# Rotary angle tables in the sessions stage: range reduction divided between VectorE and GpSimd

A Trainium2 kernel in raw Bass, reviewed for correctness before it was run.

## The reference

~~~python
import numpy as np
import jax
import jax.numpy as jnp
def _softmax(x, axis=-1):
    return jax.nn.softmax(x, axis=axis)
def _gelu(x):
    return jax.nn.gelu(x, approximate=True)
def _silu(x):
    return jax.nn.silu(x)
def _sigmoid(x):
    return jax.nn.sigmoid(x)
def _layernorm(x, axis=-1, eps=1e-05):
    m = jnp.mean(x, axis=axis, keepdims=True)
    v = jnp.var(x, axis=axis, keepdims=True)
    return (x - m) / jnp.sqrt(v + eps)
def _scatter_add(tgt, idx, src, axis=0):
    return tgt.at[idx].add(src)
def _segment_sum(src, seg, n):
    return jax.ops.segment_sum(src, seg, n)
kernel_name = 'mk_adaln_ffn_d2_seqx_r8_b31419'
def setup_inputs(seed: int=0):
    np.random.seed(seed)
    _w = jnp.asarray
    def _rec_inputs():
        import jax
        import jax.numpy as jnp
        _rk = jax.random.key(seed)
        x = 0.0001734 + 0.8201 * jax.random.normal(jax.random.fold_in(_rk, 1), (64, 32, 512), jnp.float32)
        _lenS = 32 - jax.random.randint(jax.random.fold_in(_rk, 7), (64,), 0, max(1, 32 // 4) + 1, jnp.int32)
        _lenS2 = 32 - jax.random.randint(jax.random.fold_in(_rk, 8), (64,), 0, max(1, 32 // 4) + 1, jnp.int32)
        itok_B_0_7 = jax.random.randint(jax.random.fold_in(_rk, 11), (64,), 0, 8, jnp.int32)
        itok_B_2182_4065 = jax.random.randint(jax.random.fold_in(_rk, 13), (64,), 2182, 4066, jnp.int32)
        itok_Bx16_0_63 = jax.random.randint(jax.random.fold_in(_rk, 14), (64, 16), 0, 64, jnp.int32)
        itok_B_207_1644 = jax.random.randint(jax.random.fold_in(_rk, 15), (64,), 207, 1645, jnp.int32)
        return (x, itok_B_0_7, itok_B_2182_4065, itok_Bx16_0_63, itok_B_207_1644, _lenS)
    x, itok_B_0_7, itok_B_2182_4065, itok_Bx16_0_63, itok_B_207_1644, _lenS = _rec_inputs()
    def _L0_cond_setup():
        import jax, jax.numpy as jnp
        import numpy as np
        SESSION_CHANNELS = [128, 160, 192, 224, 240, 248, 252, 32]
        N_SESS = len(SESSION_CHANNELS)
        B, MAX_C, MAX_T = (16, 32, 512)
        HID, N_SRC = (64, 32)
        key = jax.random.key(seed)
        ks = jax.random.split(key, 7)
        session_ids = jax.random.randint(ks[0], (B,), 0, N_SESS)
        chan_table = jnp.asarray(SESSION_CHANNELS)
        channel_counts = chan_table[session_ids]
        seq_lens = jax.random.randint(ks[1], (B,), MAX_T // 2, MAX_T + 1)
        x = jax.random.normal(ks[2], (B, MAX_C, MAX_T), jnp.float32)
        cmask = (jnp.arange(MAX_C)[None, :] < channel_counts[:, None]).astype(x.dtype)
        tmask = (jnp.arange(MAX_T)[None, :] < seq_lens[:, None]).astype(x.dtype)
        x = x * cmask[:, :, None] * tmask[:, None, :]
        lim1 = 1.0 / np.sqrt(MAX_C)
        W_sess = jax.random.uniform(ks[3], (N_SESS, MAX_C, HID), jnp.float32, -lim1, lim1)
        b_sess = jax.random.uniform(ks[4], (N_SESS, HID), jnp.float32, -lim1, lim1)
        lim2 = 1.0 / np.sqrt(HID)
        W2 = jax.random.uniform(ks[5], (HID, N_SRC), jnp.float32, -lim2, lim2)
        b2 = jax.random.uniform(ks[6], (N_SRC,), jnp.float32, -lim2, lim2)
        return dict(x=x, session_ids=session_ids, channel_counts=channel_counts, seq_lens=seq_lens, W_sess=W_sess, b_sess=b_sess, W2=W2, b2=b2)
    _L0_cond_all = _L0_cond_setup()
    _L0_cond_in = {k: v for k, v in _L0_cond_all.items() if k in ('W_sess', 'b_sess', 'W2', 'b2')}
    del _L0_cond_all
    def _L0_ffn_setup():
        import jax, jax.numpy as jnp
        import numpy as np
        import math
        E, DK, R = (8, 32, 16)
        SCALING = 16.0 / 16.0
        key = jax.random.key(seed)
        ks = jax.random.split(key, 7)
        Bt, S, Din, Dout = (4, 256, 512, 512)
        x = jax.random.normal(ks[0], (Bt, S, Din), jnp.float32)
        W = jax.random.normal(ks[1], (Dout, Din), jnp.float32) * 0.02
        b = jnp.zeros((Dout,), jnp.float32)
        Wq = jax.random.normal(ks[2], (E * DK, Din), jnp.float32) * 0.02
        Wk = jax.random.normal(ks[3], (E * DK, Din), jnp.float32) * 0.02
        A = jax.random.normal(ks[4], (E, R, Din), jnp.float32) * 0.02
        Bm = jax.random.normal(ks[5], (E, Dout, R), jnp.float32) * 0.02
        return {'x': x, 'W': W, 'b': b, 'Wq': Wq, 'Wk': Wk, 'A': A, 'Bm': Bm}
    _L0_ffn_all = _L0_ffn_setup()
    _L0_ffn_in = {k: v for k, v in _L0_ffn_all.items() if k in ('W', 'b', 'Wq', 'Wk', 'A', 'Bm')}
    del _L0_ffn_all
    def _L1_cond_setup():
        import jax, jax.numpy as jnp
        import numpy as np
        B, S, HID = (4, 128, 512)
        D, HQ, HK = (128, 32, 8)
        PAGES, PSIZE, NPP = (64, 32, 16)
        THETA = 10000.0
        EPS = 1e-06
        SCALE = 1.0 / float(np.sqrt(D))
        def _rmsnorm(t, w):
            var = jnp.mean(t * t, axis=-1, keepdims=True)
            return t * jax.lax.rsqrt(var + EPS) * w
        def _rope(t, pos):
            inv_freq = 1.0 / THETA ** (jnp.arange(0, D, 2, dtype=jnp.float32) / D)
            freqs = pos[..., None].astype(jnp.float32) * inv_freq
            cos = jnp.cos(freqs)[:, :, None, :]
            sin = jnp.sin(freqs)[:, :, None, :]
            t1, t2 = (t[..., :D // 2], t[..., D // 2:])
            return jnp.concatenate([t1 * cos - t2 * sin, t2 * cos + t1 * sin], axis=-1)
        key = jax.random.key(seed)
        ks = jax.random.split(key, 10)
        x = jax.random.normal(ks[0], (B, S, HID), jnp.float32)
        Wq = jax.random.normal(ks[1], (HQ * D, HID), jnp.float32) * 0.02
        Wk = jax.random.normal(ks[2], (HK * D, HID), jnp.float32) * 0.02
        Wv = jax.random.normal(ks[3], (HK * D, HID), jnp.float32) * 0.02
        Wo = jax.random.normal(ks[4], (HID, HQ * D), jnp.float32) * 0.02
        q_norm_w = jax.random.uniform(ks[5], (D,), jnp.float32)
        k_norm_w = jax.random.uniform(ks[6], (D,), jnp.float32)
        k_cache = jax.random.normal(ks[7], (PAGES, PSIZE, HK, D), jnp.float32)
        v_cache = jax.random.normal(ks[8], (PAGES, PSIZE, HK, D), jnp.float32)
        block_table = jnp.arange(B * NPP, dtype=jnp.int32).reshape(B, NPP)
        cache_seqlens = jax.random.randint(ks[9], (B,), 0, 475).astype(jnp.int32)
        return dict(x=x, Wq=Wq, Wk=Wk, Wv=Wv, Wo=Wo, q_norm_w=q_norm_w, k_norm_w=k_norm_w, k_cache=k_cache, v_cache=v_cache, block_table=block_table, cache_seqlens=cache_seqlens)
    _L1_cond_all = _L1_cond_setup()
    _L1_cond_in = {k: v for k, v in _L1_cond_all.items() if k in ('Wq', 'Wk', 'Wv', 'Wo', 'q_norm_w', 'k_norm_w', 'k_cache', 'v_cache')}
    del _L1_cond_all
    def _L1_ffn_setup():
        import jax, jax.numpy as jnp
        import numpy as np
        @jax.custom_vjp
        def ste_sign(w):
            return jnp.sign(w)
        def _ste_fwd(w):
            return (jnp.sign(w), w)
        def _ste_bwd(w, g):
            mask = ((w > -1) & (w < 1)).astype(g.dtype)
            return (g * mask,)
        ste_sign.defvjp(_ste_fwd, _ste_bwd)
        key = jax.random.key(seed)
        k = jax.random.split(key, 6)
        B, S, H, O, E = (4, 256, 512, 512, 8)
        return {'x': jax.random.normal(k[0], (B, S, H), dtype=jnp.float32), 'weight': jax.random.normal(k[1], (O, H), dtype=jnp.float32) * 0.02, 'bias': jax.random.normal(k[2], (O,), dtype=jnp.float32) * 0.02, 'gate_w': jax.random.normal(k[3], (E, H), dtype=jnp.float32) * 0.02, 'in_channel_scale': jax.random.normal(k[4], (E, H), dtype=jnp.float32), 'out_channel_scale': jax.random.normal(k[5], (E, O), dtype=jnp.float32)}
    _L1_ffn_all = _L1_ffn_setup()
    _L1_ffn_in = {k: v for k, v in _L1_ffn_all.items() if k in ('weight', 'bias', 'gate_w', 'in_channel_scale', 'out_channel_scale')}
    del _L1_ffn_all
    return {'x': x, 'itok_B_0_7': itok_B_0_7, 'itok_B_2182_4065': itok_B_2182_4065, 'itok_Bx16_0_63': itok_Bx16_0_63, 'itok_B_207_1644': itok_B_207_1644, '_lenS': _lenS, 'L0_cond_W_sess': _L0_cond_in['W_sess'], 'L0_cond_b_sess': _L0_cond_in['b_sess'], 'L0_cond_W2': _L0_cond_in['W2'], 'L0_cond_b2': _L0_cond_in['b2'], 'L0_ffn_W': _L0_ffn_in['W'], 'L0_ffn_b': _L0_ffn_in['b'], 'L0_ffn_Wq': _L0_ffn_in['Wq'], 'L0_ffn_Wk': _L0_ffn_in['Wk'], 'L0_ffn_A': _L0_ffn_in['A'], 'L0_ffn_Bm': _L0_ffn_in['Bm'], 'L1_cond_Wq': _L1_cond_in['Wq'], 'L1_cond_Wk': _L1_cond_in['Wk'], 'L1_cond_Wv': _L1_cond_in['Wv'], 'L1_cond_Wo': _L1_cond_in['Wo'], 'L1_cond_q_norm_w': _L1_cond_in['q_norm_w'], 'L1_cond_k_norm_w': _L1_cond_in['k_norm_w'], 'L1_cond_k_cache': _L1_cond_in['k_cache'], 'L1_cond_v_cache': _L1_cond_in['v_cache'], 'L1_ffn_weight': _L1_ffn_in['weight'], 'L1_ffn_bias': _L1_ffn_in['bias'], 'L1_ffn_gate_w': _L1_ffn_in['gate_w'], 'L1_ffn_in_channel_scale': _L1_ffn_in['in_channel_scale'], 'L1_ffn_out_channel_scale': _L1_ffn_in['out_channel_scale']}
def reference(x, itok_B_0_7, itok_B_2182_4065, itok_Bx16_0_63, itok_B_207_1644, _lenS, L0_cond_W_sess, L0_cond_b_sess, L0_cond_W2, L0_cond_b2, L0_ffn_W, L0_ffn_b, L0_ffn_Wq, L0_ffn_Wk, L0_ffn_A, L0_ffn_Bm, L1_cond_Wq, L1_cond_Wk, L1_cond_Wv, L1_cond_Wo, L1_cond_q_norm_w, L1_cond_k_norm_w, L1_cond_k_cache, L1_cond_v_cache, L1_ffn_weight, L1_ffn_bias, L1_ffn_gate_w, L1_ffn_in_channel_scale, L1_ffn_out_channel_scale):
    import jax
    import jax.numpy as jnp
    def _L0_cond_ref(x, session_ids, channel_counts, seq_lens, W_sess, b_sess, W2, b2):
        import jax, jax.numpy as jnp
        import numpy as np
        SESSION_CHANNELS = [128, 160, 192, 224, 240, 248, 252, 32]
        N_SESS = len(SESSION_CHANNELS)
        B, MAX_C, MAX_T = (16, 32, 512)
        HID, N_SRC = (64, 32)
        cmask = (jnp.arange(x.shape[1])[None, :] < channel_counts[:, None]).astype(x.dtype)
        xm = x * cmask[:, :, None]
        W = W_sess[session_ids]
        b = b_sess[session_ids]
        h = jnp.einsum('bct,bch->bht', xm, W) + b[:, :, None]
        h = jax.nn.gelu(h, approximate=False)
        out = jnp.einsum('bht,hs->bst', h, W2) + b2[None, :, None]
        tmask = (jnp.arange(x.shape[2])[None, :] < seq_lens[:, None]).astype(x.dtype)
        return out * tmask[:, None, :]
    def _L0_ffn_ref(x, W, b, Wq, Wk, A, Bm):
        import jax, jax.numpy as jnp
        import numpy as np
        import math
        E, DK, R = (8, 32, 16)
        SCALING = 16.0 / 16.0
        Bt, S, Din = x.shape
        result = jnp.einsum('bsi,oi->bso', x, W) + b
        q = jnp.einsum('bsi,ni->bsn', x, Wq).reshape(Bt, S, E, DK)
        k = jnp.einsum('bsi,ni->bsn', x, Wk).reshape(Bt, S, E, DK)
        scores = jnp.einsum('bsed,bsed->bse', q, k) / math.sqrt(DK)
        w = jax.nn.softmax(scores, axis=-1)
        h = jnp.einsum('bsi,eri->bser', x, A)
        combined = jnp.einsum('bse,bser,eor->bso', w, h, Bm) * SCALING
        return result + combined
    def _L1_cond_ref(x, Wq, Wk, Wv, Wo, q_norm_w, k_norm_w, k_cache, v_cache, block_table, cache_seqlens):
        import jax, jax.numpy as jnp
        import numpy as np
        B, S, HID = (4, 128, 512)
        D, HQ, HK = (128, 32, 8)
        PAGES, PSIZE, NPP = (64, 32, 16)
        THETA = 10000.0
        EPS = 1e-06
        SCALE = 1.0 / float(np.sqrt(D))
        def _rmsnorm(t, w):
            var = jnp.mean(t * t, axis=-1, keepdims=True)
            return t * jax.lax.rsqrt(var + EPS) * w
        def _rope(t, pos):
            inv_freq = 1.0 / THETA ** (jnp.arange(0, D, 2, dtype=jnp.float32) / D)
            freqs = pos[..., None].astype(jnp.float32) * inv_freq
            cos = jnp.cos(freqs)[:, :, None, :]
            sin = jnp.sin(freqs)[:, :, None, :]
            t1, t2 = (t[..., :D // 2], t[..., D // 2:])
            return jnp.concatenate([t1 * cos - t2 * sin, t2 * cos + t1 * sin], axis=-1)
        bsz, seqlen, _ = x.shape
        q = jnp.einsum('bsd,ed->bse', x, Wq).reshape(bsz, seqlen, HQ, D)
        k = jnp.einsum('bsd,ed->bse', x, Wk).reshape(bsz, seqlen, HK, D)
        v = jnp.einsum('bsd,ed->bse', x, Wv).reshape(bsz, seqlen, HK, D)
        q = _rmsnorm(q, q_norm_w)
        k = _rmsnorm(k, k_norm_w)
        pos = cache_seqlens[:, None] + jnp.arange(seqlen)[None, :]
        q = _rope(q, pos)
        k = _rope(k, pos)
        L = NPP * PSIZE
        kc = k_cache[block_table].reshape(bsz, L, HK, D)
        vc = v_cache[block_table].reshape(bsz, L, HK, D)
        k_all = jnp.concatenate([kc, k], axis=1)
        v_all = jnp.concatenate([vc, v], axis=1)
        valid_c = jnp.arange(L)[None, :] < cache_seqlens[:, None]
        valid = jnp.concatenate([valid_c, jnp.ones((bsz, seqlen), dtype=bool)], axis=1)
        rep = HQ // HK
        k_all = jnp.repeat(k_all, rep, axis=2)
        v_all = jnp.repeat(v_all, rep, axis=2)
        scores = jnp.einsum('bqhd,bkhd->bhqk', q, k_all) * SCALE
        scores = jnp.where(valid[:, None, None, :], scores, -1e+30)
        probs = jax.nn.softmax(scores, axis=-1)
        o = jnp.einsum('bhqk,bkhd->bqhd', probs, v_all)
        o = o.reshape(bsz, seqlen, HQ * D)
        return jnp.einsum('bse,de->bsd', o, Wo)
    def _L1_ffn_ref(x, weight, bias, gate_w, in_channel_scale, out_channel_scale):
        import jax, jax.numpy as jnp
        import numpy as np
        @jax.custom_vjp
        def ste_sign(w):
            return jnp.sign(w)
        def _ste_fwd(w):
            return (jnp.sign(w), w)
        def _ste_bwd(w, g):
            mask = ((w > -1) & (w < 1)).astype(g.dtype)
            return (g * mask,)
        ste_sign.defvjp(_ste_fwd, _ste_bwd)
        B, S, H = x.shape
        xf = x.reshape(-1, H)
        router_logits = xf @ gate_w.T
        routing = jax.nn.softmax(router_logits.astype(jnp.float32), axis=1).astype(x.dtype)
        in_scale = routing @ in_channel_scale
        out_scale = routing @ out_channel_scale
        wb = ste_sign(weight)
        out = xf * in_scale @ wb.T * out_scale + bias
        return out.reshape(B, S, -1)
    x = x + _L0_ffn_ref(_L0_cond_ref(x, itok_B_0_7, _lenS, itok_B_2182_4065, L0_cond_W_sess, L0_cond_b_sess, L0_cond_W2, L0_cond_b2), L0_ffn_W, L0_ffn_b, L0_ffn_Wq, L0_ffn_Wk, L0_ffn_A, L0_ffn_Bm)
    x = x + _L1_ffn_ref(_L1_cond_ref(x, L1_cond_Wq, L1_cond_Wk, L1_cond_Wv, L1_cond_Wo, L1_cond_q_norm_w, L1_cond_k_norm_w, L1_cond_k_cache, L1_cond_v_cache, itok_Bx16_0_63, itok_B_207_1644), L1_ffn_weight, L1_ffn_bias, L1_ffn_gate_w, L1_ffn_in_channel_scale, L1_ffn_out_channel_scale)
    return x
_drawn_inputs = setup_inputs
def setup_inputs(seed=0):
    import zlib
    import numpy as np
    out = dict(_drawn_inputs(seed))
    spreads = {'L0_ffn_b': (0.0, 0.1)}
    factors = {'L0_cond_b_sess': 3.179,
     'L0_ffn_Wq': 8.0,
     'L0_ffn_Wk': 8.0,
     'L0_ffn_A': 8.0,
     'L0_ffn_Bm': 8.0,
     'L1_cond_Wk': 8.0,
     'L1_cond_k_norm_w': 8.0,
     'L1_ffn_gate_w': 5.328,
     'L1_ffn_bias': 3.234}
    for name, (base, spread) in spreads.items():
        noise = np.random.default_rng([zlib.crc32(name.encode()), seed]).standard_normal(out[name].shape)
        drawn = base * np.exp(spread * noise) if base else spread * noise
        out[name] = jnp.asarray(drawn.astype(out[name].dtype))
    for name, factor in factors.items():
        out[name] = (out[name] * factor).astype(out[name].dtype)
    return out
~~~

## The kernel before

This version passed the check below.

Parts that the change does not touch are left out, as marked.

~~~python
import math
from contextlib import ExitStack
import numpy as np
import concourse.bass as bass
from concourse import mybir
F32 = mybir.dt.float32
F32R = mybir.dt.float32r
I32 = mybir.dt.int32
ALU = mybir.AluOpType
ACT = mybir.ActivationFunctionType
AX = mybir.AxisListType
P = 128
B, S, D = 64, 32, 512
BT = P // S
NT = B // BT
DC = D // P
HID = 64
NE, DK, RANK = 8, 32, 16
HQ, HK, HD = 32, 8, 128
REP = HQ // HK
PAGES, PSIZE, NPP = 64, 32, 16
L = NPP * PSIZE
G4 = 4
THETA, EPS = 10000.0, 1e-6
SCALE = 1.0 / math.sqrt(HD)
MASKED = -1e30
WO_PIECE = 4
BIG = 3e38
PI2_A = 6.28125
PI2_B = 4058 / 2**21
PI2_C = 2 * math.pi - PI2_A - PI2_B
ROUND = 12582912.0
def started(turn):
# ... lines 34 to 38 left out
def tables(nc, t, d):
    with ExitStack() as ctx:
        def sb(name, shape, dt=F32):
            return ctx.enter_context(nc.sbuf_tensor(name, shape, dt))
        def sem(name):
            return ctx.enter_context(nc.semaphore(name))
# ... lines 45 to 66 left out
        slots_made = sem("c_slots_made")
        step = sem("c_step")
        block = ctx.enter_context(nc.Block())
        n_loads = [0]
        @block.sync
        def _(sp):
            def everywhere(dst, src):
                return sp.dma_start(dst[:], src.rearrange("(o n) -> o n", o=1).to_broadcast([dst.shape[0], src.shape[0]]))
            everywhere(ids_i, d["ids"]).then_inc(ids_in, 16)
            for dst, src in ((counts_i, d["counts"]), (table_i, d["table"]), (frames_i, d["frames"]),
# ... lines 77 to 80 left out
            for i in range(2):
                sp.dma_start(t["bs"][:, i, :], d["b_sess"]).then_inc(t["small_in"], 16)
                sp.dma_start(t["w2"][i * HID:(i + 1) * HID, i * S:(i + 1) * S], d["w2"]).then_inc(t["small_in"], 16)
            for dst, src in ((t["b2"], d["b2"]), (t["freq"], d["freq"]), (t["qw"], d["qw"]), (t["kw"], d["kw"]),
                             (t["bias0"], d["b0"])):
                everywhere(dst, src).then_inc(t["small_in"], 16)
        @block.vector
        def _(dve):
            done = [0]
            def then(ins):
                done[0] += 1
                ins.then_inc(step, 1)
                dve.wait_ge(step, done[0])
            def of_tile(dst, src):
                for j in range(BT):
                    rows = slice(j * S, (j + 1) * S)
                    ins = nc.vector.tensor_copy(dst[rows, :], src[rows, :].rearrange("p (t j) -> p t j", j=BT)[:, :, j])
                return ins
            dve.wait_ge(made, 5)
            dve.wait_ge(ids_in, 16)
            then(nc.vector.tensor_copy(ids_f[:], ids_i[:]))
            then(nc.vector.tensor_copy(chan_f[:], chan_i[:]))
            then(nc.vector.tensor_scalar(t["onehot"][:], ids_f[0:8, :], chan_f[0:8, 0:1], None, ALU.is_equal))
            then(nc.vector.tensor_scalar(chan_i[:], chan_i[:], S - 1, None, ALU.bitwise_and))
            then(nc.vector.tensor_copy(chan_f[:], chan_i[:]))
            then(of_tile(id_f, ids_f))
            then(nc.vector.tensor_scalar(id_f[:], id_f[:], float(S), chan_f[:, 0:1], ALU.mult, ALU.add))
            then(nc.vector.tensor_copy(t["wrows"][:], id_f[:]))
            dve.wait_ge(loaded, 16 * n_loads[0])
            then(of_tile(count_f, counts_i))
            then(nc.vector.tensor_scalar(seen[:], count_f[:], chan_f[:, 0:1], None, ALU.is_gt))
            dve.wait_ge(slots_made, BT)
            then(nc.vector.tensor_tensor(t["seen4"][:], slots[:].unsqueeze(1).to_broadcast([P, NT, BT]),
                                         seen[:].unsqueeze(2).to_broadcast([P, NT, BT]), ALU.mult))
            then(nc.vector.tensor_copy(time_f[:], time_i[:]))
            then(nc.vector.tensor_copy(frames_f[:], frames_i[:]))
            for c in range(DC):
                then(nc.vector.tensor_scalar(t["tmask"][:, c, :], frames_f[:], time_f[:, c:c + 1], None, ALU.is_gt))
            then(of_tile(start_f, cached_i))
            then(nc.vector.tensor_scalar(t["pos"][:], start_f[:], chan_f[:, 0:1], None, ALU.add))
            then(nc.vector.tensor_copy(t["cached"][:], cached_i[:]))
            then(nc.vector.tensor_copy(t["key_no"][:], key_i[:]))
            for j in range(G4):
                rows = slice(j * S, (j + 1) * S)
                then(nc.vector.tensor_copy(pages_f[rows, :, :],
                                           table_i[rows, :].rearrange("p (b c j) -> p b c j", j=G4, b=B)[:, :, :, j]))
            then(nc.vector.tensor_scalar(pages_f[:], pages_f[:], float(PSIZE), chan_f[:, 0:1], ALU.mult, ALU.add))
            then(nc.vector.tensor_copy(t["vrows"][:], pages_f[:]))
        @block.gpsimd
        def _(pool):
            nc.gpsimd.memset(t["w2"][:], 0.0).then_inc(zeroed, 1)
            nc.gpsimd.iota(chan_i[:], pattern=[[0, 1]], base=0, channel_multiplier=1).then_inc(made, 1)
            nc.gpsimd.iota(time_i[:], pattern=[[P, DC]], base=0, channel_multiplier=1).then_inc(made, 1)
            nc.gpsimd.iota(key_i[:], pattern=[[1, L]], base=0, channel_multiplier=0).then_inc(made, 1)
            nc.gpsimd.memset(t["ident"][:], 0.0).then_inc(made, 1)
            nc.gpsimd.memset(slots[:], 0.0).then_inc(made, 1)
            pool.wait_ge(made, 5)
            for j in range(BT):
                nc.gpsimd.memset(slots[j * S:(j + 1) * S, j:j + 1], 1.0).then_inc(slots_made, 1)
            pool.wait_ge(slots_made, BT)
            nc.gpsimd.affine_select(out=t["ident"][:], in_=t["ident"][:], compare_op=ALU.not_equal, fill=1.0,
                                    base=0, pattern=[[-1, P]], channel_multiplier=1).then_inc(made, 1)
def pairs(eng, body):
    for u in range(2):
        body(u, u, 0)
    with eng.Fori(1, NT // 2 - 1) as pair:
        for u in range(2):
            body(pair * 2 + u, u, pair)
    for u in range(2):
        body(NT - 2 + u, u, NT // 2 - 1)
def below(tile, n):
    return isinstance(tile, int) and tile < n
def among_last(tile, n):
    return isinstance(tile, int) and tile >= NT - n
def sessions(nc, t, d):
    with ExitStack() as ctx:
        def sb(name, shape, dt=F32):
            return ctx.enter_context(nc.sbuf_tensor(name, shape, dt))
        def ps(name, shape):
            return ctx.enter_context(nc.psum_tensor(name, shape, F32))
        def sem(name):
            return ctx.enter_context(nc.semaphore(name))
        xt = [sb(f"s_xt{i}", [P, D]) for i in range(2)]
        wcur = [sb(f"wcur{i}", [P, BT, HID]) for i in range(2)]
        hid = [[sb(f"hid{i}_{k}", [P, D]) for k in range(2)] for i in range(2)]
        bsel = sb("bsel", [P, NT * 2])
        angle, turn = t["cosq"][:, :, 0:HD // 2], t["cosq"][:, :, HD // 2:HD]
        ypre = sb("ypre", [P, DC, BT, S])
        psH = [[ps(f"psH{i}_{k}", [P, D]) for k in range(2)] for i in range(2)]
        psY = [ps(f"psY{i}", [P, DC, BT, S]) for i in range(2)]
        psB = ps("psB", [P, B])
        x_in = [sem(f"s_x_in{i}") for i in range(2)]
        session_in = [sem(f"s_session_in{i}") for i in range(2)]
        bias_mm = sem("s_bias_mm")
        bias_ready = sem("s_bias_ready")
        wcur_ready = sem("s_wcur_ready")
        hid_mm = sem("s_hid_mm")
        hid_ready = sem("s_hid_ready")
        y_mm = sem("s_y_mm")
        ypre_ready = sem("s_ypre_ready")
        yT_ready = sem("s_yT_ready")
        angle_step = sem("s_angle_step")
        block = ctx.enter_context(nc.Block())
        @block.sync
        def _(sp):
            def load(tile, u):
                if not below(tile, 2):
                    sp.wait_ge(hid_mm, tile - 1)
                sp.dma_start(xt[u][:], d["x"][bass.ds(tile * P, P), :]).then_inc(x_in[u], 16)
            for u in range(2):
                load(u, u)
            sp.dma_start(t["w0"][:], d["w0"]).then_inc(t["weights_in"], 16)
            sp.dma_start(t["wqk"][:, :, 0, :], d["wq0"]).then_inc(t["weights_in"], 16)
            sp.dma_start(t["wqk"][:, :, 1, :], d["wk0"]).then_inc(t["weights_in"], 16)
            sp.dma_start(t["wa"][:], d["wa"]).then_inc(t["weights_in"], 16)
            sp.dma_start(t["bm"][:], d["bm"]).then_inc(t["weights_in"], 16)
            with sp.Fori(1, NT // 2) as pair:
                for u in range(2):
                    load(pair * 2 + u, u)
        @block.gpsimd
        def _(pool):
            for tile in range(NT):
                if tile >= 2:
                    pool.wait_ge(session_in[tile % 2], 16 * (tile // 2))
                nc.gpsimd.indirect_dma_start(t["wsel"][:, tile, :], None, d["w_sess"],
                                             bass.IndirectOffsetOnAxis(t["wrows"][:, tile:tile + 1], 0))\
                    .then_inc(session_in[tile % 2], 16)
            done = [0]
            def then(ins):
                done[0] += 1
                ins.then_inc(angle_step, 1)
                pool.wait_ge(angle_step, done[0])
            part = t["part"]
            pool.wait_ge(t["small_in"], 16 * t["smalls"])
            then(nc.gpsimd.tensor_tensor(angle, t["pos"][:].unsqueeze(2).to_broadcast([P, NT, HD // 2]),
                                         t["freq"][:].unsqueeze(1).to_broadcast([P, NT, HD // 2]), ALU.mult))
            for quarter, out in ((0.0, t["sin"]), (0.25, t["cos"])):
                then(nc.gpsimd.tensor_scalar(turn, angle, 1 / (2 * math.pi), quarter, ALU.mult, ALU.add))
                then(nc.gpsimd.tensor_scalar(turn, turn, ROUND, -ROUND, ALU.add, ALU.add))
                for n, pi2 in enumerate((PI2_A, PI2_B, PI2_C)):
                    then(nc.gpsimd.tensor_scalar(part[:], turn, -pi2, None, ALU.mult))
                    then(nc.gpsimd.tensor_tensor(out[:], part[:], angle if n == 0 else out[:], ALU.add))
                then(nc.gpsimd.tensor_scalar(out[:], out[:], quarter * 2 * math.pi, 3.1415925, ALU.add, ALU.min))
                then(nc.gpsimd.tensor_scalar(out[:], out[:], -3.1415925, None, ALU.max))
        @block.tensor
        def _(pe):
            def hidden(tile, u, turn):
                pe.wait_ge(x_in[u], 16 * (turn + 1))
                pe.wait_ge(wcur_ready, tile + 1)
                if not below(tile, 2):
                    pe.wait_ge(hid_ready, tile - 1)
                for k in range(2):
                    mm = pe.matmul(psH[u][k][:], wcur[u][:, 2 * k:2 * k + 2, :].rearrange("p j h -> p (j h)"), xt[u][:],
                                   start=True, stop=True)
                mm.then_inc(hid_mm, 1)
            def body(tile, u, turn):
                if not among_last(tile, 1):
                    hidden(tile + 1, 1 - u, turn + u)
                pe.wait_ge(hid_ready, tile + 1)
                if not below(tile, 2):
                    pe.wait_ge(ypre_ready, tile - 1)
                for c in range(DC):
                    for k in range(2):
                        mm = pe.matmul(psY[u][:, c, 2 * k:2 * k + 2, :], hid[u][k][:, c * P:(c + 1) * P], t["w2"][:],
                                       start=True, stop=True)
                mm.then_inc(y_mm, 1)
            pe.wait_ge(t["small_in"], 16 * t["smalls"])
            pe.matmul(psB[:], t["bs"][:].rearrange("s i h -> s (i h)"), t["onehot"][:], start=True, stop=True)\
                .then_inc(bias_mm, 1)
            hidden(0, 0, 0)
            pairs(pe, body)
        @block.scalar
        def _(act):
            def body(tile, u, turn):
                act.wait_ge(hid_mm, tile + 1)
                if not below(tile, 2):
                    act.wait_ge(y_mm, tile - 1)
                for k in range(2):
                    ins = nc.scalar.activation(hid[u][k][:], psH[u][k][:], ACT.Gelu,
                                               bias=bsel[:, bass.ds(tile * 2 + k, 1)])
                ins.then_inc(hid_ready, 1)
            act.wait_ge(bias_ready, 2)
            pairs(act, body)
        @block.vector
        def _(dve):
            def weights(tile, u, turn):
                if not below(tile, 2):
                    dve.wait_ge(hid_mm, tile - 1)
                dve.wait_ge(session_in[u], 16 * (turn + 1))
                nc.vector.tensor_tensor(wcur[u][:],
                                        t["wsel"][:, bass.ds(tile, 1), :].to_broadcast([P, BT, HID]),
                                        t["seen4"][:, bass.ds(tile, 1), :].rearrange("p a j -> p (a j)").unsqueeze(2)
                                        .to_broadcast([P, BT, HID]), ALU.mult).then_inc(wcur_ready, 1)
            def body(tile, u, turn):
                if not among_last(tile, 2):
                    weights(tile + 2, u, turn + 1)
                dve.wait_ge(y_mm, tile + 1)
                nc.vector.tensor_tensor(ypre[:], psY[u][:],
                                        t["b2"][:].unsqueeze(1).unsqueeze(1).to_broadcast([P, DC, BT, S]),
                                        ALU.add).then_inc(ypre_ready, 1)
                dve.wait_ge(ypre_ready, tile + 1)
                nc.vector.tensor_tensor(t["yT"][:, :, bass.ds(tile * P, P)].rearrange("p c (b s) -> p c b s", s=S), ypre[:],
                                        t["tmask"][:, :, bass.ds(tile * BT, BT)].unsqueeze(3)
                                        .to_broadcast([P, DC, BT, S]), ALU.mult).then_inc(yT_ready, 1)
                dve.wait_ge(yT_ready, tile + 1)
            dve.wait_ge(bias_mm, 1)
            for i in range(2):
                half = slice(i * HID, (i + 1) * HID)
                nc.vector.tensor_copy(bsel[half, :], psB[half, :].rearrange("p (n i) -> p n i", i=2)[:, :, i])\
                    .then_inc(bias_ready, 1)
            for u in range(2):
                weights(u, u, 0)
            pairs(dve, body)
def layer0(nc, t, d):
    with ExitStack() as ctx:
        def sb(name, shape, dt=F32):
            return ctx.enter_context(nc.sbuf_tensor(name, shape, dt))
        def ps(name, shape):
            return ctx.enter_context(nc.psum_tensor(name, shape, F32))
        def sem(name):
            return ctx.enter_context(nc.semaphore(name))
        xt = [sb(f"xt{i}", [P, D]) for i in range(2)]
        x1 = [sb(f"x1_{i}", [P, D]) for i in range(2)]
        yt = [sb(f"yt{i}", [P, DC, P]) for i in range(2)]
        kk = sb("kk", [P, NE * DK])
        prod = sb("prod", [P, NE * DK])
        sc = sb("sc", [P, NE])
        negm = sb("negm", [P, 1])
        ex = sb("ex", [P, NE])
        tot = sb("tot", [P, 1])
        rtot = sb("rtot", [P, 1])
        wn = sb("wn", [P, NE])
        wh = sb("wh", [P, NE, RANK])
        whT = sb("whT", [P, P])
        psR = [ps(f"psR{i}", [P, D]) for i in range(2)]
        psQK = ps("psQK", [P, 2, NE * DK])
        psA = ps("psA", [P, NE, RANK])
        psT = ps("psT", [P, P])
        psX = ps("psX", [P, DC, P])
        x_in = [sem(f"l0_x_in{i}") for i in range(2)]
        x1_out = [sem(f"l0_x1_out{i}") for i in range(2)]
        yt_ready = sem("l0_yt_ready")
        qk_mm = sem("l0_qk_mm")
        kk_ready = sem("l0_kk_ready")
        prod_ready = sem("l0_prod_ready")
        sc_ready = sem("l0_sc_ready")
        negm_ready = sem("l0_negm_ready")
        ex_ready = sem("l0_ex_ready")
        rtot_ready = sem("l0_rtot_ready")
        wn_ready = sem("l0_wn_ready")
        wh_ready = sem("l0_wh_ready")
        whT_mm = sem("l0_whT_mm")
        whT_ready = sem("l0_whT_ready")
        sum_mm = sem("l0_sum_mm")
        xb_ready = sem("l0_xb_ready")
        x1_ready = sem("l0_x1_ready")
        xT_mm = sem("l0_xT_mm")
        hi_ready = sem("l0_hi_ready")
# ... lines 339 to 360 left out
        @block.gpsimd
        def _(pool):
            done = [0]
            def then(ins):
                done[0] += 1
                ins.then_inc(table_step, 1)
                pool.wait_ge(table_step, done[0])
            pool.wait_ge(sines, 2)
            half = HD // 2
            for w, ca, sa in ((t["qw"], t["cosq"], t["sinq"]), (t["kw"], t["cosk"], t["sink"])):
                w1 = w[:, 0:half].unsqueeze(1).to_broadcast([P, NT, half])
                w2 = w[:, half:HD].unsqueeze(1).to_broadcast([P, NT, half])
                then(nc.gpsimd.tensor_tensor(ca[:, :, 0:half], t["cos"][:], w1, ALU.mult))
                then(nc.gpsimd.tensor_tensor(ca[:, :, half:HD], t["cos"][:], w2, ALU.mult))
                then(nc.gpsimd.tensor_tensor(sa[:, :, half:HD], t["sin"][:], w1, ALU.mult))
                then(nc.gpsimd.tensor_tensor(t["part"][:], t["sin"][:], w2, ALU.mult))
                then(nc.gpsimd.tensor_scalar(sa[:, :, 0:half], t["part"][:], -1.0, None, ALU.mult))
        @block.tensor
        def _(pe):
# ... lines 380 to 409 left out
        def _(act):
# ... lines 411 to 417 left out
            def body(tile, u, turn):
                act.wait_ge(qk_mm, tile + 1)
                nc.scalar.activation(kk[:], psQK[:, 1, :], ACT.Copy, scale=1.0 / math.sqrt(DK)).then_inc(kk_ready, 1)
                if not among_last(tile, 1):
                    tile_sources(tile + 1, 1 - u)
# ... lines 423 to 428 left out
            tile_sources(0, 0)
            for angle in (t["sin"], t["cos"]):
                nc.scalar.activation(angle[:], angle[:], ACT.Sin).then_inc(sines, 1)
            pairs(act, body)
            high(NT - 1)
        @block.vector
        def _(dve):
# ... lines 436 to 440 left out
            def residual(tile, u, turn):
                dve.wait_ge(x_in[u], 16 * (turn + 1))
                if not below(tile, 2):
                    dve.wait_ge(x1_out[u], 16 * turn)
                    dve.wait_ge(xT_mm, tile - 1)
                nc.vector.tensor_tensor(x1[u][:], xt[u][:], t["bias0"][:], ALU.add).then_inc(xb_ready, 1)
            def body(tile, u, turn):
                dve.wait_ge(kk_ready, tile + 1)
                nc.vector.tensor_tensor(prod[:], psQK[:, 0, :], kk[:], ALU.mult).then_inc(prod_ready, 1)
                dve.wait_ge(prod_ready, tile + 1)
                nc.vector.reduce_sum(sc[:], prod[:].rearrange("p (e k) -> p e k", k=DK), AX.X).then_inc(sc_ready, 1)
                dve.wait_ge(sc_ready, tile + 1)
                nc.vector.tensor_reduce(negm[:], sc[:], AX.X, ALU.max, negate=True).then_inc(negm_ready, 1)
                dve.wait_ge(ex_ready, tile + 1)
                nc.vector.reciprocal(rtot[:], tot[:]).then_inc(rtot_ready, 1)
                dve.wait_ge(rtot_ready, tile + 1)
                nc.vector.tensor_scalar(wn[:], ex[:], rtot[:, 0:1], None, ALU.mult).then_inc(wn_ready, 1)
                dve.wait_ge(wn_ready, tile + 1)
                nc.vector.tensor_tensor(wh[:], psA[:], wn[:].unsqueeze(2).to_broadcast([P, NE, RANK]),
                                        ALU.mult).then_inc(wh_ready, 1)
                residual(tile, u, turn)
                if not below(tile, 1):
                    low(tile - 1)
                dve.wait_ge(xb_ready, tile + 1)
                dve.wait_ge(sum_mm, tile + 1)
                nc.vector.tensor_tensor(x1[u][:], psR[u][:], x1[u][:], ALU.add).then_inc(x1_ready, 1)
            pairs(dve, body)
            low(NT - 1)
def projections(nc, t, d):
    NQ, NKC = HQ * HD // D, HK * HD // D
    NG = NQ + 2 * NKC
    U = 4
    with ExitStack() as ctx:
        def sb(name, shape, dt=F32):
            return ctx.enter_context(nc.sbuf_tensor(name, shape, dt))
        def ps(name, shape):
            return ctx.enter_context(nc.psum_tensor(name, shape, F32))
        def sem(name):
            return ctx.enter_context(nc.semaphore(name))
# ... lines 480 to 508 left out
        NN = (NQ + NKC) * NT
# ... lines 510 to 550 left out
        @block.gpsimd
        def _(pool):
            nc.gpsimd.memset(eps[:], EPS).then_inc(eps_ready, 1)
            def body(turn, u):
                n = turn * U + u
                pool.wait_ge(parts_ready, n + 1)
                nc.gpsimd.tensor_tensor(straight[u % 2][:], straight[u % 2][:], crossed[u % 2][:], ALU.add)\
                    .then_inc(sum_ready, 1)
                if started(turn):
                    pool.wait_ge(heads_mm, n - 3)
                pool.wait_ge(sum_ready, n + 1)
                nc.gpsimd.tensor_tensor(turned[u][:], straight[u % 2][:],
                                        rstd[:, u, :].unsqueeze(2).to_broadcast([P, G4, HD]), ALU.mult)\
                    .then_inc(turned_ready, 1)
            for u in range(U):
                body(0, u)
            with pool.Fori(1, NN // U) as turn:
                for u in range(U):
                    body(turn, u)
            for c in range(L // P):
                nc.gpsimd.indirect_dma_start(t["vst0"][:, c, :], None, d["v"],
                                             bass.IndirectOffsetOnAxis(t["vrows"][:, 0, c:c + 1], 0))\
                    .then_inc(t["v_in0"], 16)
# ... lines 574 to 612 left out
        def _(act):
# ... lines 614 to 619 left out
            def norms(turn, u):
                n = turn * U + u
                act.wait_ge(proj_mm, n + 1)
                for h in range(G4):
                    ins = nc.scalar.activation(squares[:, h, :], psP[u][:, h, :], ACT.Square,
                                               accum_out=ssq[:, u, h:h + 1])
                ins.then_inc(ssq_ready, 1)
                act.wait_ge(ssq_ready, n + 1)
                nc.scalar.activation(std[:, u, :], ssq[:, u, :], ACT.Sqrt, bias=eps[:, 0:1], scale=1.0 / HD)\
# ... lines 629 to 636 left out
            def chunk(g, w, turn0, peel):
                weights(g + 1, 1 - w, turn0 + w)
                if peel:
                    for u in range(U):
                        norms(0, u)
                        if u >= 2:
                            copy_out(0, u)
                with act.Fori(1 if peel else 0, NT // U) as k:
                    for u in range(U):
                        norms(g * (NT // U) + k, u)
# ... lines 647 to 666 left out
        def _(dve):
            def weights(g, w):
                for c in range(DC):
                    dve.wait_ge(whi_ready, g * DC + c + 1)
                    nc.vector.tensor_tensor(wlo[w][:, c, :], wraw[w][:, c, :], whi[w][:, c, :].bitcast(F32),
                                            ALU.subtract).then_inc(wlo_ready, 1)
            def norms(turn, u, tile, cos, sin):
                n = turn * U + u
                half = HD // 2
                dve.wait_ge(std_ready, n + 1)
                nc.vector.reciprocal(rstd[:, u, :], std[:, u, :]).then_inc(rstd_ready, 1)
                if not is_first(n, 2):
                    dve.wait_ge(turned_ready, n - 1)
                c = cos[:, bass.ds(tile, 1), :].to_broadcast([P, G4, HD])
                s = sin[:, bass.ds(tile, 1), :].to_broadcast([P, G4, HD])
                nc.vector.tensor_tensor(straight[u % 2][:], psP[u][:], c, ALU.mult)
                nc.vector.tensor_tensor(crossed[u % 2][:, :, 0:half], psP[u][:, :, half:HD], s[:, :, 0:half], ALU.mult)
                nc.vector.tensor_tensor(crossed[u % 2][:, :, half:HD], psP[u][:, :, 0:half], s[:, :, half:HD], ALU.mult)\
                    .then_inc(parts_ready, 1)
            def chunk(g, w, cos, sin, peel=False):
                weights(g + 1, 1 - w)
                if peel:
                    for u in range(U):
                        norms(0, u, u, cos, sin)
                with dve.Fori(1 if peel else 0, NT // U) as k:
                    for u in range(U):
                        norms(g * (NT // U) + k, u, k * U + u, cos, sin)
            weights(0, 0)
            chunk(0, 0, t["cosq"], t["sinq"], True)
# ... lines 696 to 702 left out
def attention(nc, t, d):
    ROWS = REP * S
    NH = HK
    STEPS = BT * NH
    NG = NT
    SPLIT = NH
    AHEAD = 5
    TURNED = 2
    NPB = NPP + 1
    CH = L // P
    QUADS = STEPS // G4
    W = L + S
    HW = W // 2
    with ExitStack() as ctx:
        def sb(name, shape, dt=F32):
            return ctx.enter_context(nc.sbuf_tensor(name, shape, dt))
        def ps(name, shape):
            return ctx.enter_context(nc.psum_tensor(name, shape, F32))
        def sem(name):
            return ctx.enter_context(nc.semaphore(name))
# ... lines 723 to 768 left out
        def zero(x, n=1):
            return isinstance(x, int) and x < n
        def groups(eng, body):
            body(0, False)
            with eng.Fori(1, NG - 1) as g:
# ... lines 774 to 822 left out
        @block.gpsimd
        def _(pool):
            nc.gpsimd.memset(vnew[:], 0.0).then_inc(zeroed, 1)
            copied = pool.alloc_register("copied")
            pool.reg_mov(copied, 0)
            def values(g, j, early=False):
                b, i = g * BT + j, j % 2
                if not early:
                    pool.wait_ge(pv_mm, b * NH - NH)
                nc.gpsimd.tensor_copy(rows[i][:], t["vrows"][:, bass.ds(b, 1), :].rearrange("p a c -> p (a c)"))\
                    .then_inc(rows_ready, 1)
                pool.reg_add(copied, copied, 1)
                pool.wait_ge(zeroed, 1)
                pool.wait_ge(rows_ready, copied)
                gather(i, 0)
            def gather(i, c):
                nc.gpsimd.indirect_dma_start(vst[i][:, c, :], None, d["v"],
                                             bass.IndirectOffsetOnAxis(rows[i][:, c:c + 1], 0)).then_inc(v_in[i], 16)
            def low(g, l):
                m, i, h = g * STEPS + l, l // NH % 2, l % NH
                pool.wait_ge(khi_ready, m + 1)
                nc.gpsimd.tensor_tensor(klo[:, h, :].rearrange("p (k n) -> p k n", n=PSIZE), kst[i][:, :, h, :],
                                        khi[:, h, :].rearrange("p (k n) -> p k n", n=PSIZE).bitcast(F32), ALU.subtract)\
# ... lines 846 to 862 left out
        def _(pe):
# ... lines 864 to 878 left out
            def transposes(g, l, last=False):
# ... lines 880 to 886 left out
                if l % G4 == G4 - 1:
                    pe.wait_ge(s_ready, m + 1 if last and l == STEPS - 1 else m + 3)
                    first = l % NH - G4 + 1
                    pe.transpose(psN, pn_sb[:, first:first + G4, :].rearrange("p h s -> p (h s)"),
# ... lines 891 to 991 left out
        def _(dve):
            def queries(g, j):
# ... lines 994 to 998 left out
                nc.vector.tensor_scalar(mask[i][:, 0:L], t["key_no"][:],
                                        t["cached"][:, bass.ds(b, 1)], MASKED, ALU.is_ge, ALU.mult).then_inc(mask_ready, 1)
            def scores_done(g, l):
                m, h = g * STEPS + l, l % NH
# ... lines 1003 to 1055 left out
def output_ffn(nc, t, d):
    PARTS = 4
    HP = HQ // PARTS
    HR = HQ // 2
    WR = WO_PIECE
    with ExitStack() as ctx:
        def sb(name, shape, dt=F32):
            return ctx.enter_context(nc.sbuf_tensor(name, shape, dt))
        def ps(name, shape):
            return ctx.enter_context(nc.psum_tensor(name, shape, F32))
        def sem(name):
            return ctx.enter_context(nc.semaphore(name))
# ... lines 1068 to 1126 left out
        NW = HQ // WR
# ... lines 1128 to 1132 left out
        def zero(x, n=1):
            return isinstance(x, int) and x < n
        def tiles(eng, body):
            body(0, 0)
            body(1, 1)
# ... lines 1138 to 1183 left out
        @block.gpsimd
        def _(pool):
            pool.wait_ge(weights_in, 16 * 4)
            def add(tile):
                pool.wait_ge(scaled, tile + 1)
                nc.gpsimd.tensor_tensor(att[:], att[:], bias1[:], ALU.add).then_inc(biased, 1)
                pool.wait_ge(biased, tile + 1)
                pool.wait_ge(x1_in, 16 * (tile + 1))
                nc.gpsimd.tensor_tensor(att[:], att[:], x1b[:], ALU.add).then_inc(fin_ready, 1)
            add(0)
            with pool.Fori(1, NT) as tile:
# ... lines 1195 to 1257 left out
        def _(act):
# ... lines 1259 to 1265 left out
            def high(tile, u, q):
# ... lines 1267 to 1272 left out
                for j in range(BT):
                    ins = nc.scalar.activation(oThi[:, q * HP:(q + 1) * HP, j * S:(j + 1) * S], src[:, j, :, :], ACT.Copy)
                ins.then_inc(oT_high, 1)
            def ffn(tile, u, k):
                if k == 0:
# ... lines 1278 to 1324 left out
        def _(dve):
# ... lines 1326 to 1329 left out
            def low(tile, q):
# ... lines 1331 to 1333 left out
                for j in range(BT):
                    at = (slice(None), slice(q * HP, (q + 1) * HP), slice(j * S, (j + 1) * S))
                    ins = nc.vector.tensor_tensor(oTlo[at], src[:, j, :, :], oThi[at].bitcast(F32), ALU.subtract)
                ins.then_inc(oT_low, 1)
            for q in range(PARTS):
                low(0, q)
# ... lines 1340 to 1343 left out
            for c in range(DC):
                dve.wait_ge(wb_in[c % 2], 16 * (c // 2 + 1))
                src = (x1b, attT)[c % 2]
                nc.vector.tensor_scalar(att[:], src[:], 0.0, None, ALU.is_lt).then_inc(sign_ready, 1)
                dve.wait_ge(sign_ready, 2 * c + 1)
                nc.vector.scalar_tensor_tensor(out=wb[:, c, :], in0=src[:], scalar=0.0, in1=att[:],
                                               op0=ALU.is_gt, op1=ALU.subtract).then_inc(sign_ready, 1)
                dve.wait_ge(sign_ready, 2 * c + 2)
            def ffn(tile, k):
                if k == 2:
                    dve.wait_ge(logit_mm, tile + 1)
                    nc.vector.tensor_reduce(rneg[:], psF[:, 0:NE], AX.X, ALU.max, negate=True).then_inc(rneg_ready, 1)
                    dve.wait_ge(rex_ready, tile + 1)
                    nc.vector.reciprocal(rrec[:], rsum[:]).then_inc(rrec_ready, 1)
                    dve.wait_ge(rrec_ready, tile + 1)
                    nc.vector.tensor_scalar(route[:], rex[:], rrec[:, 0:1], None, ALU.mult).then_inc(route_ready, 1)
                if k == 3:
                    dve.wait_ge(in_mm, tile + 1)
                    nc.vector.tensor_tensor(attT[:], psF[:], attT[:], ALU.mult).then_inc(z_ready, 1)
                if k == 4:
                    dve.wait_ge(zhi_ready, tile + 1)
                    nc.vector.tensor_tensor(zlo[:], attT[:], zhi[:].bitcast(F32), ALU.subtract).then_inc(zlo_ready, 1)
                if k == 5:
                    dve.wait_ge(ffn_mm, tile + 1)
                    dve.wait_ge(osc_ready, tile + 1)
                    nc.vector.tensor_tensor(att[:], psZ[:], att[:], ALU.mult).then_inc(scaled, 1)
            after = {0: 2, 1: 3, 2: 4, 3: 5}
            def body(tile, u):
# ... lines 1372 to 1383 left out
def adaln_ffn_program(nc, d):
    with ExitStack() as ctx:
        def sb(name, shape, dt=F32):
            return ctx.enter_context(nc.sbuf_tensor(name, shape, dt))
# ... lines 1388 to 1394 left out
        with ExitStack() as early:
            def sbe(name, shape, dt=F32):
                return early.enter_context(nc.sbuf_tensor(name, shape, dt))
# ... lines 1398 to 1402 left out
            t["wraw_in"] = [early.enter_context(nc.semaphore(f"wraw_in{i}")) for i in range(2)]
            with ExitStack() as first:
                def sbf(name, shape, dt=F32):
                    return first.enter_context(nc.sbuf_tensor(name, shape, dt))
# ... lines 1407 to 1426 left out
                t["small_in"] = first.enter_context(nc.semaphore("small_in"))
                t["smalls"] = 9
                t["weights_in"] = first.enter_context(nc.semaphore("weights_in"))
# ... lines 1430 to 1432 left out
            t["kst0"] = far.enter_context(nc.sbuf_tensor("kst0", [P, NPP + 1, HK, PSIZE], F32, side="right"))
            t["vst0"] = far.enter_context(nc.sbuf_tensor("vst0", [P, L // P, HK * HD], F32, side="right"))
            t["k_in0"] = far.enter_context(nc.semaphore("k_in0"))
            t["v_in0"] = far.enter_context(nc.semaphore("v_in0"))
# ... lines 1437 to 1439 left out
        t["wo_first_in"] = ctx.enter_context(nc.semaphore("wo_first_in"))
# ... lines 1441 to 1443 left out
def kernel(**inputs):
# ... lines 1445 to 1485 left out
    d = {name: nc.dram_tensor(name + "_dram", a.shape, mybir.dt.from_np(a.dtype), kind="ExternalInput").ap()
         for name, a in arrays.items()}
    for name, shape in (("x1", (B * S, D)), ("qT", (B, HD, HQ * S)), ("kTn", (B, HD, HK * S)),
                        ("vn", (B * S, HK * HD)), ("oT", (B, HD, HQ * S))):
        d[name] = nc.dram_tensor(name + "_dram", shape, F32, kind="Internal").ap()
    d["out"] = nc.dram_tensor("out_dram", (B * S, D), F32, kind="ExternalOutput").ap()
# ... lines 1492 to 1495 left out
~~~

## The change

The rotary angles and their reduction to the range of the Sin activation used to run as one serial chain on GpSimd, behind the session gathers. This version has VectorE form the angles and reduce the sine argument before its tile loop. GpSimd reduces the cosine argument at the same time. A shared helper `reduced_angle` emits the same arithmetic for both engines, and the second chain uses the still unused `cosk` table as its scratch.

~~~diff
--- before.py
+++ after.py
@@ -164,8 +164,9 @@
         wcur = [sb(f"wcur{i}", [P, BT, HID]) for i in range(2)]
         hid = [[sb(f"hid{i}_{k}", [P, D]) for k in range(2)] for i in range(2)]
         bsel = sb("bsel", [P, NT * 2])
         angle, turn = t["cosq"][:, :, 0:HD // 2], t["cosq"][:, :, HD // 2:HD]
+        turn2, part2 = t["cosk"][:, :, 0:HD // 2], t["cosk"][:, :, HD // 2:HD]
         ypre = sb("ypre", [P, DC, BT, S])
         psH = [[ps(f"psH{i}_{k}", [P, D]) for k in range(2)] for i in range(2)]
         psY = [ps(f"psY{i}", [P, DC, BT, S]) for i in range(2)]
         psB = ps("psB", [P, B])
@@ -178,10 +179,25 @@
         hid_ready = sem("s_hid_ready")
         y_mm = sem("s_y_mm")
         ypre_ready = sem("s_ypre_ready")
         yT_ready = sem("s_yT_ready")
-        angle_step = sem("s_angle_step")
+        angle_ready = sem("s_angle_ready")
+        sine_step = sem("s_sine_step")
+        cosine_step = sem("s_cosine_step")
         block = ctx.enter_context(nc.Block())
+        def reduced_angle(eng, ops, step, quarter, out, turn, part):
+            done = [0]
+            def then(ins):
+                done[0] += 1
+                ins.then_inc(step, 1)
+                eng.wait_ge(step, done[0])
+            then(ops.tensor_scalar(turn, angle, 1 / (2 * math.pi), quarter, ALU.mult, ALU.add))
+            then(ops.tensor_scalar(turn, turn, ROUND, -ROUND, ALU.add, ALU.add))
+            for n, pi2 in enumerate((PI2_A, PI2_B, PI2_C)):
+                then(ops.tensor_scalar(part, turn, -pi2, None, ALU.mult))
+                then(ops.tensor_tensor(out[:], part, angle if n == 0 else out[:], ALU.add))
+            then(ops.tensor_scalar(out[:], out[:], quarter * 2 * math.pi, 3.1415925, ALU.add, ALU.min))
+            then(ops.tensor_scalar(out[:], out[:], -3.1415925, None, ALU.max))
         @block.sync
         def _(sp):
             def load(tile, u):
                 if not below(tile, 2):
@@ -204,25 +220,10 @@
                     pool.wait_ge(session_in[tile % 2], 16 * (tile // 2))
                 nc.gpsimd.indirect_dma_start(t["wsel"][:, tile, :], None, d["w_sess"],
                                              bass.IndirectOffsetOnAxis(t["wrows"][:, tile:tile + 1], 0))\
                     .then_inc(session_in[tile % 2], 16)
-            done = [0]
-            def then(ins):
-                done[0] += 1
-                ins.then_inc(angle_step, 1)
-                pool.wait_ge(angle_step, done[0])
-            part = t["part"]
-            pool.wait_ge(t["small_in"], 16 * t["smalls"])
-            then(nc.gpsimd.tensor_tensor(angle, t["pos"][:].unsqueeze(2).to_broadcast([P, NT, HD // 2]),
-                                         t["freq"][:].unsqueeze(1).to_broadcast([P, NT, HD // 2]), ALU.mult))
-            for quarter, out in ((0.0, t["sin"]), (0.25, t["cos"])):
-                then(nc.gpsimd.tensor_scalar(turn, angle, 1 / (2 * math.pi), quarter, ALU.mult, ALU.add))
-                then(nc.gpsimd.tensor_scalar(turn, turn, ROUND, -ROUND, ALU.add, ALU.add))
-                for n, pi2 in enumerate((PI2_A, PI2_B, PI2_C)):
-                    then(nc.gpsimd.tensor_scalar(part[:], turn, -pi2, None, ALU.mult))
-                    then(nc.gpsimd.tensor_tensor(out[:], part[:], angle if n == 0 else out[:], ALU.add))
-                then(nc.gpsimd.tensor_scalar(out[:], out[:], quarter * 2 * math.pi, 3.1415925, ALU.add, ALU.min))
-                then(nc.gpsimd.tensor_scalar(out[:], out[:], -3.1415925, None, ALU.max))
+            pool.wait_ge(angle_ready, 1)
+            reduced_angle(pool, nc.gpsimd, cosine_step, 0.25, t["cos"], turn2, part2)
         @block.tensor
         def _(pe):
             def hidden(tile, u, turn):
                 pe.wait_ge(x_in[u], 16 * (turn + 1))
@@ -289,8 +290,13 @@
                 nc.vector.tensor_copy(bsel[half, :], psB[half, :].rearrange("p (n i) -> p n i", i=2)[:, :, i])\
                     .then_inc(bias_ready, 1)
             for u in range(2):
                 weights(u, u, 0)
+            nc.vector.tensor_tensor(angle, t["pos"][:].unsqueeze(2).to_broadcast([P, NT, HD // 2]),
+                                    t["freq"][:].unsqueeze(1).to_broadcast([P, NT, HD // 2]), ALU.mult)\
+                .then_inc(angle_ready, 1)
+            dve.wait_ge(angle_ready, 1)
+            reduced_angle(dve, nc.vector, sine_step, 0.0, t["sin"], turn, t["part"][:])
             pairs(dve, body)
 def layer0(nc, t, d):
     with ExitStack() as ctx:
         def sb(name, shape, dt=F32):
~~~

## The check

The check is the build for the chip, then a run in the instruction-level simulator with its race detector on. The run must end, and the outputs must be finite and agree with the reference within bounds. The ways it can end:

A. it passes
B. a data race: two accesses to the same memory (SBUF, PSUM or DRAM) that nothing orders, a PSUM bank conflict among them
C. a semaphore race: a wait that different increments can meet, or an increment or clear that is not ordered with a wait and can change what the wait sees
D. deadlock or hang: instructions wait on each other for ever, whether the build finds the cycle, the simulator stops, or the run times out
E. NaN or inf turns up in an output or on the way
F. wrong values: finite, but they differ from the reference by more than the check allows
G. a read of memory that was never written or still holds another tile's data, or an access out of bounds
H. the build refuses the kernel: no space, an operand or instruction that the hardware rules do not allow, or a check of the builder such as low-precision accumulation
I. the chip stops the program with an error

## The review, before the run

**Inputs of the angle product.** GpSimd used to wait for `small_in` before it read `t["freq"]`. VectorE has no such wait, but its stream starts with `dve.wait_ge(bias_mm, 1)`. PE issues the matmul that raises `bias_mm` only after `pe.wait_ge(t["small_in"], 16 * t["smalls"])`. The small loads number 2 + 2 + 5 = 9, which matches `smalls`, so all 144 increments must have arrived. The old body already reads `t["b2"]` through a chain of this kind. `t["pos"]` was written by VectorE in the earlier block.

**Angle to GpSimd.** One VectorE instruction writes `angle` and raises `angle_ready` on completion. Both VectorE and GpSimd wait for 1. Nothing else increments the semaphore, and nothing rewrites `angle` within this block.

**Scratch of the two chains.** VectorE writes `turn` (upper half of `cosq`), `part` and `sin`. GpSimd writes `turn2` and `part2` (the two halves of `cosk`) and `cos`. These sets are disjoint. `cosk` has the same layout as `cosq`, since layer0 runs one loop over both with the same slices. It is first needed in layer0, after this block ends. Allocation lines are partly left out, but both tables must live on into the projections.

**Least trusted place.** GpSimd reads `angle`, elements 0 to 63 of each `cosq` row, while VectorE writes `turn`, elements 64 to 127 of the same rows. No semaphore orders the two. The bytes never meet, but the bounding ranges overlap across the NT = 16 rows. A detector that compared only ranges would report a race. The version that passed already has two DMAs in flight into `t["wqk"][:, :, 0, :]` and `t["wqk"][:, :, 1, :]`, interleaved in the same way, with no wait between them. That points to exact access patterns, though an assumed order within one DMA queue could also explain it.

**Steps within a chain.** `then` puts an increment on every instruction and waits for it. Each chain has 2 + 3·2 + 2 = 10 steps, so `sine_step` and `cosine_step` both end at 10. Each has one incrementing engine and one waiting engine. Read-after-write on the same engine is therefore covered, including the in-place `out` and `turn` updates.

**Deadlock.** GpSimd issues all 16 gathers before it waits for `angle_ready`. Its gather waits depend only on its own earlier DMAs. VectorE needs two of those gathers in `weights(0)` and `weights(1)`, then runs the sine chain, then `pairs`. PE and ScalarE may run tiles 0 and 1 ahead and then stall on `ypre_ready`. VectorE owes them nothing that depends on GpSimd's cosine chain, so there is no cycle.

**Consumers.** layer0 ScalarE applies Sin to `sin` and `cos` with no semaphore from this stage. That relied on the block boundary before and still does. layer0 GpSimd reads `qw` and `kw` without its old direct wait, but it has passed `angle_ready`, which follows `bias_mm` and so all the small loads.

**Operands.** All tensors start at partition 0 with 128 partitions, so no VectorE instruction has inputs in different quadrants. Step-0 broadcasts of this shape are already used on VectorE for `seen4`. `turn` inside the VectorE function resolves to the enclosing slice, because only nested functions rebind the name. No SBUF is added, and two semaphores are added net.

**Numerics.** The constants, operation order and final clamps are unchanged. Adding and subtracting `ROUND` needs an fp32 result after the first addition. The Trainium skill's VectorE page gives fp32 internal compute, so the sine chain rounds as it did on GpSimd. PSUM use is unchanged.

**Chances:** A 89%, B 5%, C 1%, D 1%, E 0.5%, F 1.5%, G 1%, H 1%, I 0%.

Forecast: A.

## The result

The version passed the check.

## Which parts matter

Each of these was run through the same check:

- the change without its part at lines 293 to 293 (from `pairs(dve, body)`) of the kernel before: deadlocked ("DeadlockException: Deadlock detected! / simulate(): machine quiescent with 15 timeline(s) still parked — deadlock: /   core 0 I-271: parked on SemWait { wait: SyncWait { sync_type: semaphore, id: 122, ant_name: Some("s_angle_ready"), wait_mode: sem_ge_imm, wait_value: Some(1), wait_reg: None }, receive_overhead_ns: 35 }")

## Why

The version passed. One run with a part left out is shown, and it bears on the handoff between the engines. The rest below is read from the code.

**Angle handoff.** In code order the waiter comes first: GpSimd's `pool.wait_ge(angle_ready, 1)`, after the 16 gathers. The only increment stands later, in the VectorE function before `pairs(dve, body)`, as `.then_inc(angle_ready, 1)` on the product that writes `angle`. The run without that insertion ended in "Deadlock detected!", with a timeline parked on `s_angle_ready` at `wait_value: Some(1)`. Nothing else raises the semaphore, so with the increment gone GpSimd waits for ever. With it present, GpSimd reads `angle` only after the product is complete.

**Inputs of the product.** `t["freq"]` comes by DMA, and the product, now on VectorE, no longer has GpSimd's direct wait for it. The order comes through PE: it executes `pe.wait_ge(t["small_in"], 16 * t["smalls"])` before the matmul that raises `bias_mm`, and VectorE starts with `dve.wait_ge(bias_mm, 1)`. The loads count 2 + 2 + 5 = 9, which equals `smalls`, so 144 means that all have landed. Moving the product above the `bias_mm` wait would leave the read unordered with the DMA (not run).

**Scratch.** The sine chain writes `turn` (upper half of `cosq`), `t["part"]` and `t["sin"]`. The cosine chain writes `turn2`, `part2` (both halves of `cosk`) and `t["cos"]`. Only `angle` is shared, and both chains only read it. Passing `turn` to both calls would have put two unordered writers on the same bytes (not run).

**Interleaved halves.** GpSimd reads elements 0 to 63 of each `cosq` row while VectorE writes elements 64 to 127 of the same rows, and nothing orders the two. The bytes are disjoint, and the race detector reported nothing.

**Steps on one engine.** `then` increments and waits after each of the 10 instructions of a chain. The Trainium skill's VectorE page warns that the drain after an instruction does not make a read of its result by the next one safe. The wait in `then` covers this on VectorE, and the GpSimd chain keeps the same waits. A chain without these waits was not run.

**Progress.** Before its sine chain VectorE needs only `bias_mm` and the first gather on each `session_in`. PE can compute `hidden(0)`, `hidden(1)` and the tile 0 output matmuls. It then stops in `hidden(2)`, which needs `wcur_ready` at 3, while `weights(0)` and `weights(1)` give 2. After the chain, VectorE's `weights(2)` supplies the third. It needs `hid_mm` at 1 and `session_in[0]` at 32, and neither depends on VectorE's later work or on the cosine chain.

**Later readers.** layer0's Sin activations read `t["sin"]` and `t["cos"]` with no semaphore from this stage. They rest on the end of the block, as before. layer0's GpSimd tables overwrite `cosq`, `cosk` and `part` only after `pool.wait_ge(sines, 2)`.

**Not settled.** The check compares within bounds, so it does not show that VectorE produces the same bits as GpSimd did. No time was reported. The one part left out speaks for the handoff alone.

## On a chip

The simulator pass does not show how far the two chains overlap on a chip: the Trainium skill's SBUF page says that VectorE in a 2-port mode, or with two SBUF inputs against a GpSimd read, shares an exclusive port pair with GpSimd, and the later instruction waits. That concerns speed, not results. Whether adding and subtracting `ROUND` inside one `tensor_scalar` rounds the same way on both engines of a chip is supported by nothing shown beyond the fp32 arithmetic stated for VectorE and for GpSimd's ordinary elementwise path.

## The review in hindsight

The forecast was right. Two steps decided it. The first traced the missing `small_in` wait through PE's matmul to `bias_mm`, with nine loads counted. The second listed what each chain writes and found the sets disjoint. The run with the VectorE part left out agrees with the claim that one instruction alone raises `angle_ready`.

The place it trusted least, the interleaved halves of `cosq`, drew no report from the race detector. The review rightly kept a small chance there and said why its precedent was not conclusive.

One detail in the deadlock paragraph is wrong: "PE and ScalarE may run tiles 0 and 1 ahead and then stall on `ypre_ready`." For tile 1, `body` first calls `hidden(2)`, and `pe.wait_ge(wcur_ready, tile + 1)` asks for 3 while only 2 have been given. PE therefore stalls earlier, before the tile 1 output matmuls, and on a different semaphore. The conclusion survives, because VectorE's first trip needs `hid_mm` at 1 and `y_mm` at 1 from PE, which PE has reached, and `session_in[0]` at 32, which comes from gathers that GpSimd issues before its cosine chain.

## What to carry to other kernels

When part of a chain moves to another engine, list every wait that the old engine executed before it, and find for each operand what now orders it, directly or through a third engine. Give each engine its own scratch and step semaphore, and hand shared data over by a semaphore raised on the producing instruction itself. Check that this increment is really issued: with the part that holds it left out, the run here deadlocked with a wait parked on that semaphore. Keep the wait between dependent VectorE instructions, since program order alone does not make the read safe.
